# A change to a kernel

A Trainium2 kernel in Tile for eight cores. Each change is traced through the code before it is run; then its result is given, and at the end why.

## The inputs

From the reference program:

~~~python
kernel_name = 'mk_seq_preln_d1_jaxref_r8_8f780b'
~~~

The reference program's inputs, by name, type and shape, before any split over the cores:

~~~text
L0_attn_x: bfloat16 [4, 1024, 128]
L0_attn_ln_w: bfloat16 [128]
L0_attn_ln_b: bfloat16 [128]
L0_attn_wq: bfloat16 [16, 128, 8]
L0_attn_wk: bfloat16 [16, 128, 8]
L0_attn_wv: bfloat16 [16, 128, 8]
L0_attn_wo: bfloat16 [128, 128]
L0_ffn_rw: bfloat16 [8, 128]
L0_ffn_rb: bfloat16 [8]
L0_ffn_w1: bfloat16 [8, 128, 512]
L0_ffn_b1: bfloat16 [8, 512]
L0_ffn_w2: bfloat16 [8, 512, 128]
L0_ffn_b2: bfloat16 [8, 128]
L0_ffn_sw1: bfloat16 [128, 512]
L0_ffn_sb1: bfloat16 [512]
L0_ffn_sw2: bfloat16 [512, 128]
L0_ffn_sb2: bfloat16 [128]
~~~

## The kernel

This version passes the check below. Lines that stand in the diff are not repeated here, as marked.

~~~python
from concourse import mybir, bass
F32 = mybir.dt.float32
BF = mybir.dt.bfloat16
H16 = mybir.dt.float16
U32 = mybir.dt.uint32
I32 = mybir.dt.int32
ACT = mybir.ActivationFunctionType
ALU = mybir.AluOpType
AX = mybir.AxisListType
ET = mybir.EngineType
EPS = 1e-5
CAP = 512.0
SC = 1.0 / (8.0 ** 0.5)
SLO, SHI = 1e-30, 1e30
PAY = 68
def input_shard_spec():
    return {"L0_attn_x": (("core_a", "core_b"), None, None)}
def kernel(tc, ins, outs):
    nc = tc.nc
    pid = nc.partition_id()
    par = pid % 2
    V, G, PE, S = nc.vector, nc.gpsimd, nc.tensor, nc.scalar
    with tc.tile_pool(name="sb", bufs=1) as sb, \
            tc.tile_pool(name="wk", bufs=2) as wk, \
            tc.tile_pool(name="pp", bufs=4) as ppool, \
            tc.tile_pool(name="ps", bufs=1, space=bass.MemoryType.PSUM) as ps:
        xd = ins["L0_attn_x"]
        x_k = sb.tile([128, 8, 128], BF, name="x_k")
        x_o = sb.tile([128, 4, 128], BF, name="x_o")
        x_rows = xd[0]
# ... lines 31 to 45 stand in the diff
        rw_raw = sb.tile([8, 128], BF, name="rw_raw")
        nc.sync.dma_start(out=rw_raw[:], in_=ins["L0_ffn_rw"][:])
        rb_bc = sb.tile([128, 8], BF, name="rb_bc")
        nc.sync.dma_start(out=rb_bc[:], in_=ins["L0_ffn_rb"][:].rearrange("(o e) -> o e", o=1).broadcast_to([128, 8]))
        w1r = sb.tile([128, 9, 512], BF, name="w1r")
        w1l = sb.tile([128, 9, 512], BF, name="w1l")
        b1r = sb.tile([9, 512], BF, name="b1r")
        w2r = sb.tile([128, 9, 4, 128], BF, name="w2r")
        b2bc = sb.tile([128, 9, 128], BF, name="b2bc")
        nc.sync.dma_start(out=w1r[:, 0:8, :], in_=ins["L0_ffn_w1"][:].rearrange("e d f -> d e f"))
        nc.sync.dma_start(out=w1l[:, 0:8, :], in_=ins["L0_ffn_w1"][:, 127:128, :].rearrange("e o f -> o e f").broadcast_to([128, 8, 512]))
        nc.sync.dma_start(out=w1r[:, 8, :], in_=ins["L0_ffn_sw1"][:])
        nc.sync.dma_start(out=w1l[:, 8, :], in_=ins["L0_ffn_sw1"][127:128, :].broadcast_to([128, 512]))
        nc.sync.dma_start(out=b1r[0:8, :], in_=ins["L0_ffn_b1"][:])
        nc.sync.dma_start(out=b1r[8:9, :], in_=ins["L0_ffn_sb1"][:].rearrange("(o f) -> o f", o=1))
        nc.sync.dma_start(out=w2r[:, 0:8], in_=ins["L0_ffn_w2"][:].rearrange("e (p c) d -> p e c d", c=4))
        nc.sync.dma_start(out=w2r[:, 8], in_=ins["L0_ffn_sw2"][:].rearrange("(p c) d -> p c d", c=4))
# ... lines 63 to 100 stand in the diff
        x1 = sb.tile([128, 4, 128], F32, name="x1")
        uT = sb.tile([128, 512], H16, name="uT")
        mine = sb.tile([128, PAY], BF, name="mine")
# ... lines 104 to 110 stand in the diff
                V.bn_stats(st[:, i, :], x_k[:, 2 * t + i, :])
            for i in range(2):
                V.bn_aggr(mv[:, i, :], st[:, i, :])
            pw = wk.tile([128, 2], F32, name="pw")
# ... lines 115 to 120 stand in the diff
            prepd[t] = yn
        def prep_tr(t):
            yn = prepd[t]
            tp = ps.tile([128, 2, 128], H16, name="tp", tag="misc")
            for i in range(2):
                PE.transpose(tp[:, i, :], yn[:, i], id16[:])
            yT = wk.tile([128, 2, 128], H16, name="yT")
            V.tensor_scalar(yT[:], tp[:], ln_wb[:, 0:1], ln_wb[:, 1:2], ALU.mult, ALU.add)
            prepd[t] = yT
        def prep_qk(t):
            yT = prepd[t]
            kq = ps.tile([128, 2, 256], F32, name="kq", tag="acc" if t == 0 else "misc")
            yf = yT[:].rearrange("p a b -> p (a b)")
            PE.matmul(kq[:, 0, :], lhsT=wraw["q"], rhs=yf, start=True, stop=True)
            PE.matmul(kq[:, 1, :], lhsT=wraw["k"], rhs=yf, start=True, stop=True)
            QT = wk.tile([128, 128], H16, name="QT")
            V.tensor_copy(QT[:], kq[:, 0, :].rearrange("p (i two) -> p two i", two=2)[:, bass.ds(par, 1), :].rearrange("p o i -> p (o i)"))
            if t == 0:
# ... lines 139 to 150 stand in the diff
        def own_ln():
            st = wk.tile([128, 4, 6], F32, name="st4")
            mv = wk.tile([128, 4, 2], F32, name="mv4")
            for i in range(4):
                V.bn_stats(st[:, i, :], x_o[:, i, :])
            for i in range(4):
                V.bn_aggr(mv[:, i, :], st[:, i, :])
            pw = wk.tile([128, 4], F32, name="pw4")
# ... lines 159 to 181 stand in the diff
            units.append((t, 2 * t, 1, False))
            units.append((t, 2 * t + 1, 0, True))
            for kb in range(2 * t):
                units.append((t, kb, 0, False))
                units.append((t, kb, 1, False))
        def scores(u):
            t, kb, hg, half = u
            sc = ps.tile([128, 2, 512], F32, name="sc", tag="sc", bufs=3)
            for b_ in range(2):
                if half:
                    rhs = QBD[:, t, 8 * b_:8 * b_ + 8, 64:128]
                    o = sc[:, b_, :].rearrange("p (h q) -> p h q", q=64)
                else:
                    h0 = 8 * hg + 4 * b_
                    rhs = QBD[:, t, h0:h0 + 4, :]
                    o = sc[:, b_, :].rearrange("p (h q) -> p h q", q=128)
                PE.matmul(o, lhsT=KT[:, kb * 128:(kb + 1) * 128], rhs=rhs, start=True, stop=True)
            return sc
        def expo(u, sc):
# ... lines 201 to 206 stand in the diff
                return pz[t % 2]
            pv = p[:].rearrange("p (h q) -> p h q", q=128)
            if kb == 2 * t:
                V.tensor_tensor(pv[:, :, 0:64], pv[:, :, 0:64], cmask[:].unsqueeze(1).broadcast_to([128, 8, 64]), ALU.mult)
            return p
        acc = {}
        def av(u, p):
            t, kb, hg, half = u
            if "a" not in acc:
                acc["a"] = ps.tile([128, 2, 16, 16], F32, name="acc", tag="acc")
# ... lines 217 to 223 stand in the diff
            else:
                for k in range(8):
                    h = 8 * hg + k
                    PE.matmul(a[:, t % 2, h, 0:9], lhsT=p[:, k * 128:(k + 1) * 128], rhs=VA[:, kb, h, 0:9], start=False, stop=False, skip_group_check=True)
        pd = {}
        def post0(t):
            a = acc["a"]
            aS = wk.tile([128, 16, 9], F32, name="aS")
            V.tensor_copy(aS[:], a[:, t % 2, :, 0:9])
            rec = wk.tile([128, 16], F32, name="rec")
            V.reciprocal(rec[:], aS[:, :, 8])
# ... lines 235 to 240 stand in the diff
            V.scalar_tensor_tensor(ok[:], aS[:, :, 8], SHI, okl[:], ALU.is_le, ALU.mult)
            with nc.allow_low_precision("counts up to 16 are exact in bf16"):
                V.tensor_reduce(mine[:, 64 + t:65 + t], ok[:], AX.X, ALU.add)
        def post1(t):
            at = pd[t]
            atp = ps.tile([128, 128], H16, name="atp", tag="misc")
            PE.transpose(atp[:], at[:].rearrange("p h e -> p (h e)"), id16[:])
            aT = wk.tile([128, 128], H16, name="aT")
            V.tensor_copy(aT[:], atp[:])
            pd[t] = aT
        def post2(t):
            aT = pd[t]
            op = ps.tile([128, 128], F32, name="op", tag="misc")
            PE.matmul(op[:], lhsT=aT[:], rhs=wo_raw[:], start=True, stop=True)
            V.tensor_tensor(x1[:, t, :], op[:], zx[:, t, :], ALU.add)
            st = wk.tile([128, 6], F32, name="st2")
            V.bn_stats(st[:], x1[:, t, :])
            mv = wk.tile([128, 2], F32, name="mv2")
            V.bn_aggr(mv[:], st[:])
            ve = wk.tile([128, 1], F32, name="ve")
# ... lines 261 to 266 stand in the diff
        def post3(t):
            u = pd[t]
            up = ps.tile([128, 128], F32, name="up", tag="misc")
            PE.transpose(up[:], u[:], id32[:])
            u32 = wk.tile([128, 128], F32, name="u32")
            V.tensor_copy(u32[:], up[:])
            V.tensor_scalar(uT[:, t * 128:(t + 1) * 128], u32[:], m127[:, 0:1], m127[:, 1:2], ALU.mult, ALU.add)
            pd[t] = u32
        def post4(t):
            u32 = pd[t]
            lg = ps.tile([128, 8], F32, name="lg", tag="misc")
            PE.matmul(lg[:], lhsT=u32[:], rhs=rwT[:], start=True, stop=True)
            lgs = wk.tile([128, 8], F32, name="lgs")
            V.tensor_tensor(lgs[:], lg[:], rb_bc[:], ALU.add)
            mx = wk.tile([128, 8], F32, name="mx")
            V.max(mx[:], lgs[:])
            ix = wk.tile([128, 8], U32, name="ix")
            V.max_index(ix[:], mx[:], lgs[:])
            ixf = wk.tile([128, 2], F32, name="ixf")
# ... lines 286 to 371 stand in the diff
            rt = {}
            def prefix(Ebh, key):
                s1 = wk.tile([128, 8, 16], BF, name="s1")
                s1v = s1[:].rearrange("p e (b t) -> p b t e", t=4)
                for b_ in range(4):
                    V.tensor_tensor(s1v[:, b_], Ebh[:, b_, 0], Ebh[:, b_, 1], ALU.add)
                inc_ = wk.tile([128, 8, 16], BF, name="inc_")
                V.tensor_tensor_scan(inc_[:].rearrange("p e b -> p (e b)"), smask[:].rearrange("p e b -> p (e b)"),
                                     s1[:].rearrange("p e b -> p (e b)"), 0.0, ALU.mult, ALU.add)
# ... lines 381 to 387 stand in the diff
                    mm(Pv[:, b_, 0], strict_m1[:], s1v[:, b_])
                    mm(Pv[:, b_, 1], strict_m1[:], Ebh[:, b_, 1])
                    mm(Pv[:, b_, 1], incl_m1[:], Ebh[:, b_, 0])
                    mm(Pv[:, b_, 0], onesb[:], incv[:, b_])
# ... lines 392 to 403 stand in the diff
                posp = wk.tile([128, 32], F32, name="posp")
                V.tensor_reduce(posp[:], tmp[:].rearrange("p r t e -> p (r t) e"), AX.X, ALU.add)
                ovf = sb.tile([128, 32], F32, name="ovf")
                V.tensor_single_scalar(ovf[:], posp[:], CAP, op=ALU.is_ge)
                used = sb.tile([128, 8], F32, name="used")
                V.tensor_single_scalar(used[:], P1[:, 32, :], CAP, op=ALU.min)
                E2m = sb.tile([128, 32, 8], BF, name="E2m")
# ... lines 411 to 419 stand in the diff
                V.tensor_copy(e1o[:], E1[:, bass.ds(pid, 1)].rearrange("p o t e -> p (o t) e"))
                e2o = wk.tile([128, 4, 8], F32, name="e2o")
                V.tensor_copy(e2o[:], E2m[:, ow, :])
                oo = wk.tile([128, 4], F32, name="oo")
                V.tensor_copy(oo[:], ovf[:, ow])
                pu = wk.tile([128, 4, 8], F32, name="pu")
                V.tensor_tensor(pu[:], P2[:, ow, :], used[:].unsqueeze(1).broadcast_to([128, 4, 8]), ALU.add)
                V.tensor_tensor(pu[:], pu[:], e2o[:], ALU.mult)
                val = wk.tile([128, 4], F32, name="val")
                V.tensor_reduce(val[:], pu[:], AX.X, ALU.add)
                tk = wk.tile([128, 4], F32, name="tk")
                V.tensor_single_scalar(tk[:], val[:], CAP, op=ALU.is_lt)
                t2 = wk.tile([128, 4], F32, name="t2")
                V.tensor_tensor(t2[:], tk[:], oo[:], ALU.mult)
                V.tensor_tensor(M[:, :, 8], oo[:], t2[:], ALU.subtract)
                a1 = wk.tile([128, 4, 8], F32, name="a1")
                V.tensor_tensor(a1[:], e1o[:], oo[:].unsqueeze(2).broadcast_to([128, 4, 8]), ALU.mult)
# ... lines 437 to 494 stand in the diff
                    for c in range(4):
# ... lines 496 to 503 stand in the diff
~~~

## The check

Each version is built for the chip and then run in the instruction-level simulator with its race detector on. The run must end, and the outputs must be finite and agree with the reference within bounds. A version can fail by a data race, a semaphore race, a deadlock, NaN or inf, wrong values, a read of memory that it has not written, or a refusal by the build. The simulator fills memory that was never written with NaN and refuses most reads of bytes that still belong to an earlier tile. Tile gives a tile its slot at its first write; tiles of one tag take their slots in the order in which the code first writes them, while other ready work may be reordered; a deadlock over slots is found when the kernel is built. The race detector takes semaphore waits and drains, with what follows from them, as order. Queue order serves between TensorE's matmuls and transposes, except in the row-tile case below; on another engine it does not order a compute instruction's write after an earlier compute instruction's read, whatever the distance. It also counts as data races, when nothing orders them, two engines on one PSUM bank and 32-partition quadrant, reads included; two matmuls from different row tiles of one tiling mode into one bank and quadrant; and two Pool instructions in which different Q7 cores both read or both write the same 16 partitions, the cores being counted from each operand's start partition. A wait on an engine's compute instruction covers its earlier compute instructions. Most reads of SBUF or PSUM bytes last written under another tensor's name are refused, padding included.

## Change 1, to the kernel above

~~~diff
--- before.py
+++ after.py
@@ -31,15 +31,17 @@
         x_par = x_rows.rearrange("(t p two) d -> two p t d", two=2, p=128)
         x_blk = x_rows.rearrange("(k p) d -> p k d", p=128)
         nc.sync.dma_start(out=x_k[:, 0:2], in_=x_blk[:, 0:2])
+        lnwb = sb.tile([128, 2], BF, name="lnwb")
+        nc.scalar.dma_start(out=lnwb[:, 0:1], in_=ins["L0_attn_ln_w"][:].rearrange("(p o) -> p o", o=1))
+        nc.scalar.dma_start(out=lnwb[:, 1:2], in_=ins["L0_attn_ln_b"][:].rearrange("(p o) -> p o", o=1))
         wraw = {}
-        for nm, eng in (("q", nc.scalar), ("k", nc.sync), ("v", nc.scalar)):
+        for nm, eng in (("q", nc.sync), ("k", nc.scalar), ("v", nc.sync)):
             w = sb.tile([128, 16, 8], BF, name="wraw_" + nm)
             eng.dma_start(out=w[:], in_=ins["L0_attn_w" + nm][:].rearrange("h d e -> d h e"))
             wraw[nm] = w[:].rearrange("p h e -> p (h e)")
-        lnwb = sb.tile([128, 2], BF, name="lnwb")
-        nc.sync.dma_start(out=lnwb[:, 0:1], in_=ins["L0_attn_ln_w"][:].rearrange("(p o) -> p o", o=1))
-        nc.scalar.dma_start(out=lnwb[:, 1:2], in_=ins["L0_attn_ln_b"][:].rearrange("(p o) -> p o", o=1))
-        nc.sync.dma_start(out=x_k[:, 2:8], in_=x_blk[:, 2:8])
+            if nm == "k":
+                nc.sync.dma_start(out=x_k[:, 2:4], in_=x_blk[:, 2:4])
+        nc.sync.dma_start(out=x_k[:, 4:8], in_=x_blk[:, 4:8])
         nc.sync.dma_start(out=x_o[:], in_=x_par[bass.ds(par, 1)].rearrange("o p t d -> p (o t) d"))
         wo_raw = sb.tile([128, 128], BF, name="wo_raw")
         nc.sync.dma_start(out=wo_raw[:], in_=ins["L0_attn_wo"][:])
@@ -63,38 +65,57 @@
         nc.sync.dma_start(out=b2bc[:, 0:8], in_=ins["L0_ffn_b2"][:].rearrange("(o e) f -> o e f", o=1).broadcast_to([128, 8, 128]))
         nc.sync.dma_start(out=b2bc[:, 8], in_=ins["L0_ffn_sb2"][:].rearrange("(o f) -> o f", o=1).broadcast_to([128, 128]))
         mhalf = sb.tile([128, 4], F32, name="mhalf")
-        V.memset(mhalf[:], -0.5)
         jmp = sb.tile([128, 128], F32, name="jmp")
-        G.iota(jmp[:], pattern=[[1, 128]], base=0, channel_multiplier=-1, allow_small_or_imprecise_dtypes=True)
         bi = sb.tile([128, 16], F32, name="bi")
-        G.iota(bi[:], pattern=[[-8, 16]], base=0, channel_multiplier=1, allow_small_or_imprecise_dtypes=True)
         mi = sb.tile([128, 64], F32, name="mi")
-        G.iota(mi[:], pattern=[[2, 64]], base=0, channel_multiplier=-1, allow_small_or_imprecise_dtypes=True)
         iota8 = sb.tile([128, 8], F32, name="iota8")
-        G.iota(iota8[:], pattern=[[1, 8]], base=0, channel_multiplier=0, allow_small_or_imprecise_dtypes=True)
         id16 = sb.tile([128, 128], H16, name="id16")
-        V.tensor_single_scalar(id16[:], jmp[:], 0.0, op=ALU.is_equal)
         bml = sb.tile([128, 16], F32, name="bml")
-        V.tensor_single_scalar(bml[:], bi[:], 7.0, op=ALU.is_le)
         bm = sb.tile([128, 16], H16, name="bm")
-        V.scalar_tensor_tensor(bm[:], bi[:], 0.0, bml[:], ALU.is_ge, ALU.mult)
+        BM = sb.tile([128, 16, 128], H16, name="BM")
         ln_wb = sb.tile([128, 2], F32, name="ln_wb")
-        V.tensor_copy(ln_wb[:], lnwb[:])
         cm2 = sb.tile([128, 2, 64], BF, name="cm2")
-        V.tensor_single_scalar(cm2[:, 0, :], mi[:], 0.0, op=ALU.is_ge)
-        V.tensor_single_scalar(cm2[:, 1, :], mi[:], -1.0, op=ALU.is_ge)
         cmask = sb.tile([128, 64], BF, name="cmask")
-        V.tensor_copy(cmask[:], cm2[:, bass.ds(par, 1), :].rearrange("p o f -> p (o f)"))
-        zz = sb.tile([128, 256], BF, name="zz")
-        V.memset(zz[:], 0.0)
+        zz = sb.tile([128, 264], BF, name="zz")
         VA = sb.tile([128, 8, 16, 10], H16, name="VA")
-        V.memset(VA[:, :, :, 8:9], 1.0)
         pz = [sb.tile([128, 16, 128], BF, name="pz%d" % i) for i in range(2)]
-        for i in range(2):
-            V.memset(pz[i][:, :, 0:64], 0.0)
         m127 = sb.tile([128, 2], F32, name="m127")
-        V.tensor_single_scalar(m127[:, 1:2], jmp[:, 0:1], -126.5, op=ALU.is_le)
-        V.tensor_single_scalar(m127[:, 0:1], jmp[:, 0:1], -126.5, op=ALU.is_ge)
+        id32 = sb.tile([128, 128], F32, name="id32")
+        strict_m1 = sb.tile([128, 128], BF, name="strict_m1")
+        incl_m1 = sb.tile([128, 128], BF, name="incl_m1")
+        onesb = sb.tile([128, 128], BF, name="onesb")
+        smask = sb.tile([128, 8, 16], BF, name="smask")
+        def consts_a():
+            G.iota(bi[:], pattern=[[-8, 16]], base=0, channel_multiplier=1, allow_small_or_imprecise_dtypes=True)
+            G.iota(jmp[:], pattern=[[1, 128]], base=0, channel_multiplier=-1, allow_small_or_imprecise_dtypes=True)
+            G.iota(mi[:], pattern=[[2, 64]], base=0, channel_multiplier=-1, allow_small_or_imprecise_dtypes=True)
+            G.iota(iota8[:], pattern=[[1, 8]], base=0, channel_multiplier=0, allow_small_or_imprecise_dtypes=True)
+            V.memset(mhalf[:], -0.5)
+            V.memset(VA[:, :, :, 8:9], 1.0)
+            V.memset(pz[0][:, :, 0:64], 0.0)
+            V.tensor_single_scalar(bml[:], bi[:], 7.0, op=ALU.is_le)
+            V.scalar_tensor_tensor(bm[:], bi[:], 0.0, bml[:], ALU.is_ge, ALU.mult)
+            V.tensor_copy(BM[:, 0:8], bm[:, 0:8].unsqueeze(2).broadcast_to([128, 8, 128]))
+        def consts_b():
+            V.tensor_single_scalar(id16[:], jmp[:], 0.0, op=ALU.is_equal)
+        def consts_c():
+            V.tensor_copy(BM[:, 8:16], bm[:, 8:16].unsqueeze(2).broadcast_to([128, 8, 128]))
+        def consts_d():
+            V.tensor_single_scalar(cm2[:, 0, :], mi[:], 0.0, op=ALU.is_ge)
+            V.tensor_single_scalar(cm2[:, 1, :], mi[:], -1.0, op=ALU.is_ge)
+            V.tensor_copy(cmask[:], cm2[:, bass.ds(par, 1), :].rearrange("p o f -> p (o f)"))
+            V.memset(zz[:], 0.0)
+            V.memset(pz[1][:, :, 0:64], 0.0)
+        def consts_e():
+            V.tensor_single_scalar(m127[:, 1:2], jmp[:, 0:1], -126.5, op=ALU.is_le)
+            V.tensor_single_scalar(m127[:, 0:1], jmp[:, 0:1], -126.5, op=ALU.is_ge)
+            V.tensor_single_scalar(id32[:], jmp[:], 0.0, op=ALU.is_equal)
+        def consts_f():
+            G.tensor_scalar(strict_m1[:], jmp[:], 0.0, 1.0, ALU.is_gt, ALU.subtract)
+            G.tensor_scalar(incl_m1[:], jmp[:], 0.0, 1.0, ALU.is_ge, ALU.subtract)
+            G.memset(onesb[:], 1.0)
+            G.memset(smask[:], 1.0)
+            G.memset(smask[:, :, 0:1], 0.0)
         KT = sb.tile([128, 1024], H16, name="KT")
         QBD = sb.tile([128, 4, 16, 128], H16, name="QBD")
         zx = sb.tile([128, 4, 128], F32, name="zx")
@@ -104,7 +125,7 @@
         rwT = sb.tile([128, 8], F32, name="rwT")
         w1c = sb.tile([128, 9, 4, 128], H16, name="w1c")
         prepd = {}
-        def prep_ln(t):
+        def prep_lnA(t):
             st = wk.tile([128, 2, 6], F32, name="st")
             mv = wk.tile([128, 2, 2], F32, name="mv")
             for i in range(2):
@@ -115,6 +136,9 @@
             V.tensor_scalar(pw[:], mv[:, :, 1], 1.0 + EPS, EPS * EPS, ALU.mult, ALU.add)
             rs = wk.tile([128, 2], F32, name="rs")
             G.tensor_tensor(rs[:], pw[:], mhalf[:, 0:2], ALU.pow)
+            prepd[t] = (mv, rs)
+        def prep_lnB(t):
+            mv, rs = prepd[t]
             yn = wk.tile([128, 2, 128], H16, name="yn")
             for i in range(2):
                 V.tensor_scalar(yn[:, i], x_k[:, 2 * t + i, :], mv[:, i, 0:1], rs[:, i:i + 1], ALU.subtract, ALU.mult)
@@ -139,12 +163,13 @@
                 S.copy(KT[:, t * 256:(t + 1) * 256], kq[:, 1, :])
             else:
                 V.tensor_copy(KT[:, t * 256:(t + 1) * 256], kq[:, 1, :])
-            for hf in range(2):
-                V.tensor_tensor(QBD[:, t, 8 * hf:8 * hf + 8, :], QT[:].unsqueeze(1).broadcast_to([128, 8, 128]),
-                                bm[:, 8 * hf:8 * hf + 8].unsqueeze(2).broadcast_to([128, 8, 128]), ALU.mult)
+            qts[t] = QT
+        qts = {}
+        def qbd(t, h0, h1):
+            V.tensor_tensor(QBD[:, t, h0:h1, :], qts[t][:].unsqueeze(1).broadcast_to([128, h1 - h0, 128]), BM[:, h0:h1, :], ALU.mult)
         def prep_v(t):
             yT = prepd[t]
-            vp = ps.tile([128, 2, 128], F32, name="vp", tag="misc")
+            vp = ps.tile([128, 2, 128], F32, name="vp", tag="acc" if t == 0 else "misc")
             for j in range(2):
                 PE.matmul(vp[:, j, :], lhsT=yT[:, j, :], rhs=wraw["v"], start=True, stop=True)
             V.tensor_copy(VA[:, 2 * t:2 * t + 2, :, 0:8], vp[:].rearrange("p j (h e) -> p j h e", e=8))
@@ -159,23 +184,27 @@
             V.tensor_scalar(pw[:], mv[:, :, 1], EPS, None, ALU.add)
             rs = wk.tile([128, 4], F32, name="rs4")
             G.tensor_tensor(rs[:], pw[:], mhalf[:], ALU.pow)
-            for t in range(4):
-                zt = wk.tile([128, 128], F32, name="zt")
-                G.tensor_scalar(zt[:], x_o[:, t, :], mv[:, t, 0:1], rs[:, t:t + 1], ALU.subtract, ALU.mult)
-                G.tensor_tensor(zx[:, t, :], zt[:], x_o[:, t, :], ALU.add)
+            own["mv"], own["rs"] = mv, rs
+        own = {}
+        def own_z(t):
+            mv, rs = own["mv"], own["rs"]
+            zt = wk.tile([128, 128], F32, name="zt")
+            G.tensor_scalar(zt[:], x_o[:, t, :], mv[:, t, 0:1], rs[:, t:t + 1], ALU.subtract, ALU.mult)
+            G.tensor_tensor(zx[:, t, :], zt[:], x_o[:, t, :], ALU.add)
         def rw_prep():
             idb = sb.tile([8, 8], BF, name="idb")
             V.tensor_copy(idb[:], id16[0:8, 0:8])
             rp = ps.tile([128, 8], BF, name="rp", tag="misc")
             PE.transpose(rp[:], rw_raw[:], idb[:])
             V.tensor_copy(rwT[:], rp[:])
-        def w1_prep():
-            b1h = sb.tile([9, 4, 128], H16, name="b1h")
-            G.tensor_copy(b1h[:], b1r[:].rearrange("e (f c) -> e c f", c=4))
-            for e in range(9):
-                G.tensor_tensor(w1c[:, e], w1r[:, e, :].rearrange("p (f c) -> p c f", c=4),
-                                w1l[:, e, :].rearrange("p (f c) -> p c f", c=4), ALU.subtract)
-            nc.sync.dma_start(out=w1c[127:128].rearrange("p e c f -> p e (c f)"), in_=b1h[:].rearrange("e c f -> e (c f)"))
+        b1h = sb.tile([9, 4, 128], H16, name="b1h")
+        def w1_prep(e):
+            G.tensor_tensor(w1c[:, e], w1r[:, e, :].rearrange("p (f c) -> p c f", c=4),
+                            w1l[:, e, :].rearrange("p (f c) -> p c f", c=4), ALU.subtract)
+            if e == 0:
+                G.tensor_copy(b1h[:], b1r[:].rearrange("e (f c) -> e c f", c=4))
+            if e == 8:
+                nc.sync.dma_start(out=w1c[127:128].rearrange("p e c f -> p e (c f)"), in_=b1h[:].rearrange("e c f -> e (c f)"))
         units = []
         for t in range(4):
             units.append((t, 2 * t, 0, False))
@@ -201,6 +230,9 @@
             t, kb, hg, half = u
             p = ppool.tile([128, 1024], BF, name="p")
             S.activation(p[:], sc[:].rearrange("p a b -> p (a b)"), ACT.Exp, scale=SC)
+            return p
+        def mask(u, p):
+            t, kb, hg, half = u
             if half:
                 V.tensor_tensor(pz[t % 2][:, :, 64:128], p[:].rearrange("p (h q) -> p h q", q=64),
                                 cmask[:].unsqueeze(1).broadcast_to([128, 16, 64]), ALU.mult)
@@ -217,7 +249,7 @@
             a = acc["a"]
             if t not in acc:
                 acc[t] = True
-                PE.matmul(a[:, t % 2].rearrange("p a b -> p (a b)"), lhsT=zz[:, 0:128], rhs=zz[:], start=True, stop=False, skip_group_check=True)
+                PE.matmul(a[:, t % 2].rearrange("p a b -> p (a b)"), lhsT=zz[:, 0:128], rhs=zz[:, 0:256], start=True, stop=False, skip_group_check=True)
             if half:
                 for h in range(16):
                     PE.matmul(a[:, t % 2, h, 0:9], lhsT=p[:, h, :], rhs=VA[:, kb, h, 0:9], start=False, stop=False, skip_group_check=True)
@@ -235,6 +267,10 @@
             at = wk.tile([128, 16, 8], H16, name="at")
             V.tensor_tensor(at[:], aS[:, :, 0:8], rec[:].unsqueeze(2).broadcast_to([128, 16, 8]), ALU.mult)
             pd[t] = at
+            aSd[t] = aS
+        aSd = {}
+        def guard(t):
+            aS = aSd[t]
             okl = wk.tile([128, 16], F32, name="okl")
             V.tensor_single_scalar(okl[:], aS[:, :, 8], SLO, op=ALU.is_ge)
             ok = wk.tile([128, 16], F32, name="ok")
@@ -261,6 +297,9 @@
             V.tensor_scalar(ve[:], mv[:, 1:2], EPS, None, ALU.add)
             rs = wk.tile([128, 1], F32, name="rs2")
             G.tensor_tensor(rs[:], ve[:], mhalf[:, 0:1], ALU.pow)
+            pd[t] = (mv, rs)
+        def post2b(t):
+            mv, rs = pd[t]
             u = wk.tile([128, 128], F32, name="u")
             V.tensor_scalar(u[:], x1[:, t, :], mv[:, 0:1], rs[:], ALU.subtract, ALU.mult)
             pd[t] = u
@@ -286,86 +325,123 @@
             V.tensor_copy(ixf[:], ix[:, 0:2])
             V.tensor_tensor(mine[:, 16 * t:16 * t + 16].rearrange("p (s e) -> p s e", s=2), iota8[:].unsqueeze(1).broadcast_to([128, 2, 8]),
                             ixf[:].unsqueeze(2).broadcast_to([128, 2, 8]), ALU.is_equal)
-        id32 = sb.tile([128, 128], F32, name="id32")
-        with tc.manual_schedule(engines={ET.PE, ET.Activation}):
-            prep_ln(0)
+        with tc.manual_schedule():
+            consts_a()
+            prep_lnA(0)
+            consts_b()
+            V.tensor_copy(ln_wb[:], lnwb[:])
+            prep_lnB(0)
             prep_tr(0)
             prep_qk(0)
-            scs = {0: scores(units[0]), 1: scores(units[1])}
+            qbd(0, 0, 4)
+            qbd(0, 4, 8)
+            scs = {0: scores(units[0])}
+            prep_lnA(1)
+            consts_c()
+            qbd(0, 8, 16)
+            scs[1] = scores(units[1])
             prep_v(0)
-            prep_ln(1)
+            prep_lnB(1)
             prep_tr(1)
-            V.tensor_single_scalar(id32[:], jmp[:], 0.0, op=ALU.is_equal)
+            consts_d()
             first = {t: min(i for i, u in enumerate(units) if u[0] == t) for t in range(4)}
             side = {}
             def at_iter(n, f, *a):
                 side.setdefault(n, []).append((f, a))
             at_iter(0, prep_qk, 1)
+            at_iter(0, qbd, 1, 0, 8)
             at_iter(1, prep_v, 1)
-            at_iter(1, own_ln)
-            at_iter(2, w1_prep)
-            for t in (2, 3):
-                n0 = first[t] - (7 if t == 2 else 9)
-                at_iter(n0, prep_ln, t)
-                at_iter(n0 + 2, prep_tr, t)
-                at_iter(n0 + 3, prep_qk, t)
-                at_iter(n0 + 4, prep_v, t)
-            at_iter(first[1] + 4, rw_prep)
-            for t in range(3):
-                n0 = first[t + 1] + (3 if t == 0 else 2)
-                for i, f in enumerate((post0, post1, post2, post3, post4)):
-                    at_iter(n0 + (0, 1, 2, 4, 5)[i], f, t)
+            at_iter(1, qbd, 1, 8, 16)
+            at_iter(2, prep_lnA, 2)
+            at_iter(2, rw_prep)
+            at_iter(2, own_ln)
+            at_iter(3, own_z, 0)
+            at_iter(3, prep_lnB, 2)
+            at_iter(4, prep_tr, 2)
+            at_iter(4, post0, 0)
+            at_iter(5, prep_qk, 2)
+            at_iter(6, post1, 0)
+            at_iter(6, qbd, 2, 0, 8)
+            at_iter(7, prep_v, 2)
+            at_iter(7, consts_e)
+            at_iter(8, post2, 0)
+            at_iter(9, post2b, 0)
+            at_iter(9, qbd, 2, 8, 16)
+            at_iter(10, post3, 0)
+            at_iter(11, post4, 0)
+            at_iter(10, own_z, 1)
+            at_iter(11, prep_lnA, 3)
+            at_iter(12, prep_lnB, 3)
+            at_iter(12, guard, 0)
+            at_iter(11, post0, 1)
+            at_iter(12, post1, 1)
+            at_iter(13, post2, 1)
+            at_iter(14, post2b, 1)
+            at_iter(14, prep_tr, 3)
+            at_iter(15, post3, 1)
+            at_iter(16, prep_qk, 3)
+            at_iter(17, qbd, 3, 0, 8)
+            at_iter(18, qbd, 3, 8, 16)
+            at_iter(18, prep_v, 3)
+            at_iter(17, post4, 1)
+            at_iter(19, guard, 1)
+            at_iter(18, own_z, 2)
+            at_iter(22, post0, 2)
+            at_iter(23, post1, 2)
+            at_iter(24, post2, 2)
+            at_iter(25, post2b, 2)
+            at_iter(26, post3, 2)
+            at_iter(27, post4, 2)
+            at_iter(28, guard, 2)
+            at_iter(27, own_z, 3)
+            at_iter(29, consts_f)
+            for e, n in enumerate((4, 5, 9, 14, 16, 17, 19, 20, 22)):
+                at_iter(n, w1_prep, e)
             N = len(units)
             prev = None
             for n, u in enumerate(units):
                 p = expo(u, scs.pop(n))
                 if n + 2 < N:
                     scs[n + 2] = scores(units[n + 2])
+                for f, a in side.get(n, []):
+                    f(*a)
+                pm = mask(u, p)
                 if prev is not None:
                     av(*prev)
-                for f, a in side.get(n, []):
-                    f(*a)
-                prev = (u, p)
+                prev = (u, pm)
             av(*prev)
             M = sb.tile([128, 4, 9], F32, name="M")
-            NEV = 6
             ysb = {}
             hsd = {}
-            def ffn_hA(e):
-                hs = wk.tile([128, 4, 384], BF, name="hs", bufs=3)
-                for cp in range(2):
+            def ffn_hA(e, cps=(0, 1)):
+                if e not in hsd:
+                    hsd[e] = wk.tile([128, 4, 384], BF, name="hs", bufs=3)
+                hs = hsd[e]
+                for cp in cps:
                     sc = ps.tile([128, 2, 512], F32, name="sc", tag="sc", bufs=3)
                     for c in range(2):
                         PE.matmul(sc[:, c, 0:384], lhsT=w1c[:, e, 2 * cp + c, :], rhs=uT[:, 0:384], start=True, stop=True)
                     S.activation(hs[:, 2 * cp:2 * cp + 2, :], sc[:, :, 0:384], ACT.Gelu)
-                hsd[e] = hs
-            def ffn_yA(e):
+            yps = {}
+            def ymm(e):
                 hs = hsd.pop(e)
                 y = ps.tile([128, 3, 128], F32, name="y", tag="acc")
                 for k in range(3):
                     for c in range(4):
                         PE.matmul(y[:, k, :], lhsT=hs[:, c, k * 128:(k + 1) * 128], rhs=w2r[:, e, c, :], start=(c == 0), stop=(c == 3))
+                yps[e] = y
+            def yev(e):
                 yy = sb.tile([128, 3, 128], F32, name="ysb%d" % e)
-                V.tensor_tensor(yy[:], y[:], b2bc[:, e].unsqueeze(1).broadcast_to([128, 3, 128]), ALU.add)
+                V.tensor_tensor(yy[:], yps.pop(e)[:], b2bc[:, e].unsqueeze(1).broadcast_to([128, 3, 128]), ALU.add)
                 ysb[e] = yy
-            def combA(e):
-                for t in range(3):
-                    V.scalar_tensor_tensor(x1[:, t, :], ysb[e][:, t, :], M[:, t, e:e + 1], x1[:, t, :], ALU.mult, ALU.add)
+            def comb(e, t):
+                V.scalar_tensor_tensor(x1[:, t, :], ysb[e][:, t, :], M[:, t, e:e + 1], x1[:, t, :], ALU.mult, ALU.add)
             every = sb.tile([128, 8, PAY], BF, name="every")
             def exchange():
                 with tc.collective(replica_groups=[list(range(8))], shared_outs=[every[:]], sems=1) as cc:
                     (recv,) = cc.sems
                     inc = cc.remote_dma_broadcast_einops(every[:], mine[:], remote_sem=recv, repeat="R p f -> S p R f")
                     cc.wait_inc(recv, inc, acquire=[every[:]])
-            strict_m1 = sb.tile([128, 128], BF, name="strict_m1")
-            G.tensor_scalar(strict_m1[:], jmp[:], 0.0, 1.0, ALU.is_gt, ALU.subtract)
-            incl_m1 = sb.tile([128, 128], BF, name="incl_m1")
-            G.tensor_scalar(incl_m1[:], jmp[:], 0.0, 1.0, ALU.is_ge, ALU.subtract)
-            onesb = sb.tile([128, 128], BF, name="onesb")
-            G.memset(onesb[:], 1.0)
-            smask = sb.tile([128, 8, 16], BF, name="smask")
-            G.memset(smask[:], 1.0)
-            G.memset(smask[:, :, 0:1], 0.0)
             ev5 = every[:, :, 0:64].rearrange("p r (t s e) -> p r t s e", t=4, s=2)
             E1 = ev5[:, :, :, 0, :]
             E2 = ev5[:, :, :, 1, :]
@@ -381,7 +457,7 @@
                 incv = inc_[:].rearrange("p e (b t) -> p b t e", t=4)
                 P = ps.tile([128, 33, 8], F32, name="P" + key, tag="misc")
                 Pv = P[:, 0:32, :].rearrange("p (b h t) e -> p b h t e", b=4, h=2)
-                PE.matmul(P[:].rearrange("p a e -> p (a e)"), lhsT=zz[:, 0:128], rhs=zzw[:], start=True, stop=False, skip_group_check=True)
+                PE.matmul(P[:].rearrange("p a e -> p (a e)"), lhsT=zz[:, 0:128], rhs=zz[:], start=True, stop=False, skip_group_check=True)
                 def mm(out, lhsT, rhs):
                     PE.matmul(out, lhsT=lhsT, rhs=rhs, start=False, stop=False, skip_group_check=True)
                 for b_ in range(4):
@@ -392,12 +468,11 @@
                     mm(Pv[:, b_, 1], onesb[:], incv[:, b_])
                 mm(P[:, 32, :], onesb[:], inc_[:, :, 15])
                 rt["P" + key] = P
-            zzw = sb.tile([128, 264], BF, name="zzw")
-            G.memset(zzw[:], 0.0)
             def bh(x):
                 return x.rearrange("p (b h) t e -> p b h t e", h=2)
-            def route1():
+            def route1a():
                 prefix(bh(E1), "1")
+            def route1b():
                 P1 = rt["P1"]
                 tmp = wk.tile([128, 8, 4, 8], F32, name="tmp")
                 V.tensor_tensor(tmp[:], P1[:, 0:32, :].rearrange("p (r t) e -> p r t e", t=4), E1, ALU.mult)
@@ -411,9 +486,10 @@
                 V.tensor_tensor(E2m[:].rearrange("p (r t) e -> p r t e", t=4), E2,
                                 ovf[:].rearrange("p (r t) -> p r t", t=4).unsqueeze(3).broadcast_to([128, 8, 4, 8]), ALU.mult)
                 rt.update(ovf=ovf, used=used, E2m=E2m)
-            def route2():
+            def route2a():
+                prefix(rt["E2m"][:].rearrange("p (b h t) e -> p b h t e", b=4, h=2), "2")
+            def route2b():
                 ovf, used, E2m = rt["ovf"], rt["used"], rt["E2m"]
-                prefix(E2m[:].rearrange("p (b h t) e -> p b h t e", b=4, h=2), "2")
                 P2 = rt["P2"]
                 ow = bass.ds(pid * 4, 4)
                 e1o = wk.tile([128, 4, 8], F32, name="e1o")
@@ -437,58 +513,18 @@
                 V.tensor_tensor(a1[:], e1o[:], a1[:], ALU.subtract)
                 V.tensor_tensor(e2o[:], e2o[:], t2[:].unsqueeze(2).broadcast_to([128, 4, 8]), ALU.mult)
                 V.tensor_tensor(M[:, :, 0:8], a1[:], e2o[:], ALU.add)
-            post0(3)
-            ffn_hA(0)
-            post1(3)
-            post2(3)
-            ffn_hA(1)
-            ffn_yA(0)
-            post3(3)
-            post4(3)
-            exchange()
-            ffn_hA(2)
-            ffn_yA(1)
-            ffn_hA(3)
-            ffn_yA(2)
-            route1()
-            ffn_hA(4)
-            ffn_yA(3)
-            route2()
-            ffn_hA(5)
-            ffn_yA(4)
-            for e in range(5):
-                combA(e)
-            for e in range(6, 9):
-                ffn_hA(e)
-                ffn_yA(e - 1)
-                combA(e - 1)
-            ffn_yA(8)
-            combA(8)
             odst = outs[0][:].rearrange("b (t p h) d -> t p b (h d)", t=4, h=2)
-            def gather(t0, nt):
-                outt = sb.tile([128, nt, 128], BF, name="out%d" % t0)
-                V.tensor_copy(outt[:], x1[:, t0:t0 + nt, :])
-                al = [sb.tile([128, 8, 128], BF, name="all%d" % (t0 + i)) for i in range(nt)]
-                with tc.collective(replica_groups=[list(range(8))], shared_outs=[a[:] for a in al], sems=1) as cc:
+            def gather(t):
+                outt = sb.tile([128, 128], BF, name="out%d" % t)
+                V.tensor_copy(outt[:], x1[:, t, :])
+                al = sb.tile([128, 8, 128], BF, name="all%d" % t)
+                with tc.collective(replica_groups=[list(range(8))], shared_outs=[al[:]], sems=1) as cc:
                     (recv,) = cc.sems
-                    inc = 0
-                    for i in range(nt):
-                        inc += cc.remote_dma_broadcast_einops(al[i][:], outt[:, i, :], remote_sem=recv, repeat="R p f -> S p R f")
-                    cc.wait_inc(recv, inc, acquire=[a[:] for a in al])
-                for i in range(nt):
-                    nc.sync.dma_start(out=odst[t0 + i], in_=al[i][:].rearrange("p (b h) d -> p b (h d)", h=2))
-            gather(0, 3)
-            y_prev = None
-            def ffn_yB(e, ne, hs):
-                y = ps.tile([128, 2, 128], F32, name="yB", tag=("acc", "misc")[(e // 2) % 2])
-                for k in range(ne):
-                    for c in range(4):
-                        PE.matmul(y[:, k, :], lhsT=hs[:, k, c, :], rhs=w2r[:, e + k, c, :], start=(c == 0), stop=(c == 3))
-                yy = wk.tile([128, 2, 128], F32, name="yyB")
-                V.tensor_tensor(yy[:, 0:ne], y[:, 0:ne], b2bc[:, e:e + ne], ALU.add)
-                for k in range(ne):
-                    V.scalar_tensor_tensor(x1[:, 3, :], yy[:, k, :], M[:, 3, e + k:e + k + 1], x1[:, 3, :], ALU.mult, ALU.add)
-            for e in range(0, 9, 2):
+                    inc = cc.remote_dma_broadcast_einops(al[:], outt[:], remote_sem=recv, repeat="R p f -> S p R f")
+                    cc.wait_inc(recv, inc, acquire=[al[:]])
+                nc.sync.dma_start(out=odst[t], in_=al[:].rearrange("p (b h) d -> p b (h d)", h=2))
+            hB, yB = {}, {}
+            def ffn_hB(e):
                 ne = min(2, 9 - e)
                 sc = ps.tile([128, 2, 512], F32, name="sc", tag="sc", bufs=3)
                 for k in range(ne):
@@ -496,8 +532,70 @@
                         PE.matmul(sc[:, k, c * 128:(c + 1) * 128], lhsT=w1c[:, e + k, c, :], rhs=uT[:, 384:512], start=True, stop=True)
                 hs = wk.tile([128, 2, 4, 128], BF, name="hsB", bufs=3)
                 S.activation(hs[:, 0:ne].rearrange("p a c f -> p a (c f)"), sc[:, 0:ne, :], ACT.Gelu)
-                if y_prev is not None:
-                    ffn_yB(*y_prev)
-                y_prev = (e, ne, hs)
-            ffn_yB(*y_prev)
-            gather(3, 1)
+                hB[e] = hs
+            def ymmB(e):
+                ne = min(2, 9 - e)
+                y = ps.tile([128, 2, 128], F32, name="yB", tag=("misc", "acc")[(e // 2) % 2])
+                hs = hB.pop(e)
+                for k in range(ne):
+                    for c in range(4):
+                        PE.matmul(y[:, k, :], lhsT=hs[:, k, c, :], rhs=w2r[:, e + k, c, :], start=(c == 0), stop=(c == 3))
+                yB[e] = y
+            def combB(e):
+                ne = min(2, 9 - e)
+                yy = wk.tile([128, 2, 128], F32, name="yyB")
+                V.tensor_tensor(yy[:, 0:ne], yB.pop(e)[:, 0:ne], b2bc[:, e:e + ne], ALU.add)
+                for k in range(ne):
+                    V.scalar_tensor_tensor(x1[:, 3, :], yy[:, k, :], M[:, 3, e + k:e + k + 1], x1[:, 3, :], ALU.mult, ALU.add)
+            post0(3)
+            ffn_hA(0)
+            post1(3)
+            guard(3)
+            post2(3)
+            ffn_hA(1)
+            ymm(0)
+            post2b(3)
+            post3(3)
+            yev(0)
+            ffn_hA(2, (0,))
+            post4(3)
+            exchange()
+            ffn_hA(2, (1,))
+            ymm(1)
+            yev(1)
+            ffn_hA(3)
+            ymm(2)
+            yev(2)
+            route1a()
+            ffn_hA(4)
+            ymm(3)
+            yev(3)
+            route1b()
+            route2a()
+            ffn_hA(5)
+            ymm(4)
+            yev(4)
+            route2b()
+            for e in range(6, 9):
+                ffn_hA(e)
+                ymm(e - 1)
+                yev(e - 1)
+                for ee in ((0, 1), (2, 3), (4, 5))[e - 6]:
+                    for t in range(3):
+                        comb(ee, t)
+            ffn_hB(0)
+            ymm(8)
+            yev(8)
+            for t in range(3):
+                for e in range(6, 9):
+                    comb(e, t)
+                gather(t)
+                ffn_hB(2 + 2 * t)
+                ymmB(2 * t)
+                combB(2 * t)
+            ffn_hB(8)
+            ymmB(6)
+            combB(6)
+            ymmB(8)
+            combB(8)
+            gather(3)
~~~

### Trace

1. The diff in order:
 - Input DMAs move between queues. `x_k` is now loaded as 0:2, 2:4 and 4:8, and `lnwb` is loaded ahead of `wraw`.
 - Constants move into `consts_a` to `consts_f`. New `BM` is [128,16,128] H16, `zz` grows to 264 columns, and `id32` and the routing masks are allocated early.
 - `prep_ln` splits into `prep_lnA` and `prep_lnB`. QBD writing becomes `qbd(t, h0, h1)`, reading `qts` and `BM`.
 - `vp` for t=0 uses tag "acc". `own_z` and `w1_prep(e)` become per item.
 - `mask` splits from `expo`, `guard` from `post0`, and `post2b` from `post2`.
 - `tc.manual_schedule()` now has no engine list, and side work has new iteration numbers. Within an iteration the order is `expo`, `scores`, sides, `mask`, `av(prev)`.
 - FFN functions split into `ymm`, `yev`, `comb`, `ymmB` and `combB`. Routes split into a and b, and `gather` runs per t.

2. Loads. `x_k` blocks 2:4 and 4:8 together cover the old 2:8. `lnwb` columns 0 and 1 are both loaded before `V.tensor_copy(ln_wb[:], lnwb[:])`. All three `wraw` entries are loaded. These bytes are covered.

3. Constants.
 - `consts_a` writes `bi`, `jmp`, `mi`, `iota8`, `mhalf`, `bm` and `BM[:, 0:8]`. `consts_b` writes `id16` before `prep_tr(0)`.
 - `consts_c` writes `BM[:, 8:16]` before `qbd(0, 8, 16)`.
 - `consts_d` writes `cmask`, `zz` and `pz[1]` before the loop. The first user of `zz` is `av` in iteration 1.
 - `consts_e` at iteration 7 writes `id32` and `m127`, ahead of `post3(0)` at 10.
 - `consts_f` at 29 precedes `route1a`.
 Every constant has its writer ahead of its first reader.

4. PSUM tags. Could a tile's later reader sit behind the next tile of the same one-buffer tag?
 - "acc": `kq`(0) is read inside `prep_qk(0)` and `vp`(0) inside `prep_v(0)`. The accumulator is first written by `av` in iteration 1 and last read in `post0(3)`. Then each `ymm(e)` is followed by `yev(e)` before the next `ymm`.
 - "misc": every prep and post tile is written and read in one function. `P1` spans `route1a` to `route1b`, with only "sc" and "acc" tiles between. `P2` comes after the last P1 read, and its own reads are in `route2b`.
 - `yB` alternates misc, acc, misc, acc, misc, each evacuated by its `combB` at once.
 No slot cycle appears.

5. Two-buffer `wk` tiles. `aS`(0) lives from iteration 4 to `guard` at 12, `aS`(1) from 11 to 19, and `aS`(2) from 22, so at most two are live. `yT`(2) lives 4 to 7 and `yT`(3) 14 to 18. `QT`(1) ends at iteration 1 and `QT`(2) begins at 5. `mv4` and `rs4` are allocated once. `hs` for e=2 is held in `hsd` across both half calls, with three buffers. These counts fit.

6. Unit numbering, needed for the rest. t=0 has three units: (0,0,0), (0,0,1) and (0,1,half), indices 0 to 2. t=1 has 3+4 = 7, indices 3 to 9. t=2 has 3+8 = 11, indices 10 to 20. t=3 has 3+12 = 15, indices 21 to 35. So N = 36.

7. Does `post0` follow all of its accumulation? `av` for unit n is issued at the end of iteration n+1. Unit 2 is done in iteration 3, and `post0(0)` is at 4. Unit 9 is done in 10, with `post0(1)` at 11. Unit 20 is done in 21, with `post0(2)` at 22. The zeroing matmul for the next t comes at the end of iterations 4, 11 and 22, after the sides. The PSUM page of the Trainium skill says a first matmul clears the bits of the whole bank but not its data. No earlier group is still open at those points, so the shared bank holds.

8. Does `scores` find QBD and KT written? The loop calls `scs[n + 2] = scores(units[n + 2])` before `for f, a in side.get(n, [])`, so side work of iteration n is later than the scores of unit n+2.
 - Unit 0 (heads 0:8): `qbd(0,0,4)` and `qbd(0,4,8)` precede it. Unit 1 (heads 8:16): `qbd(0,8,16)` precedes it.
 - Unit 3 = (1,2,0) is scored in iteration 1. `prep_qk(1)` and `qbd(1,0,8)` are in iteration 0. Written.
 - Unit 4 = (1,2,1) is scored in iteration 2. `qbd(1,8,16)` is in iteration 1. Written.
 - Unit 10 = (2,4,0) is scored in iteration 8. `prep_qk(2)` is at 5 and `qbd(2,0,8)` at 6. Written.
 - Unit 11 = (2,4,1) is scored in iteration 9. `hg` = 1 gives `h0 = 8 * hg + 4 * b_` = 8 and 12, so the matmuls read `QBD[:, 2, 8:16, :]`. Its only writer is `at_iter(9, qbd, 2, 8, 16)`, a side of iteration 9, issued after those scores.
 - Unit 21 = (3,6,0) is scored in iteration 19, unit 22 in 20. `qbd` for t=3 is at 17 and 18. Written.

9. Can anything close the unit 11 case? No other line writes heads 8 to 15 of t=2. QBD is a single `sb` tile with no memset. Dependencies come from program order, so the matmul read is recorded first and the later `qbd` becomes a write after a read. The engine order cannot rescue it. The bytes, 8 heads × 128 × 2 = 2048 per partition, are unwritten when unit 11's matmuls stream them. They hold the simulator's NaN fill, on every core.

10. Remaining places. VA for t=2 is written at 7, before `av` of unit 10 at 11; for t=3 at 18, before 22. `w1_prep` ends at 22, ahead of `ffn_hA`. `guard(3)` and `post4(3)` precede `exchange()`. `comb(ee, t)` runs after `route2b` has written M. These hold.

11. Weighing: one fault stands, certain on every schedule: the scores of unit 11 read half of QBD's t=2 block before its writer. Slots and build rules show nothing earlier. The run should be expected to stop on, or be poisoned by, a read of never-written SBUF. Since the cause is that read, it is forecast as such, with NaN as the other name it could be reported under.

Verdict before the run: it reads memory that it has not written, or goes out of bounds (chance of passing: 4 in 100).

### Result

The version read memory that it had not written, or went out of bounds.

~~~text
concourse.bass_interp.WorkerFailure: Worker process crashed during simulation: 1 (exit code 1), 2 (exit code 1), 3 (exit code 1), 4 (exit code 1), 5 (exit code 1), 6 (exit code 1), 7 (exit code 1), 8 (exit code 1)
Worker 1 raised RuntimeError: Attempt to read data for sbuf tensor QBD_172 (id: 43) accessed memory that's uninitialized
(The other workers' errors are in this exception's `raised`, and on stderr.)
~~~

## Trying a fix

Steps 8 and 9 found this fault: the `QBD_172` of Worker 1's message is `QBD`, whose t=2 heads 8 to 15 are scored for unit 11 in iteration 9, ahead of `at_iter(9, qbd, 2, 8, 16)`. The writer has to be a side of iteration 8 or earlier.

~~~diff
--- before.py
+++ after.py
@@ -367,5 +367,5 @@
             at_iter(8, post2, 0)
             at_iter(9, post2b, 0)
-            at_iter(9, qbd, 2, 8, 16)
+            at_iter(8, qbd, 2, 8, 16)
             at_iter(10, post3, 0)
             at_iter(11, post4, 0)
~~~

In iteration 8 the scores read only heads 0 to 7 of t=2; the sides then write heads 8 to 15, before iteration 9 scores unit 11. `QT` for t=2 exists since iteration 5 and its next write is at 5 plus 11, so two buffers suffice. Space is unchanged. The other blocks, `VA`, `zx` and the constants are written ahead of their readers. A later race or slot fault hidden by the early stop is the main risk. Chance of passing: 86 in 100.

The patched version passed the check.

The run confirms that issuing `qbd(2, 8, 16)` before unit 11's scores cures the fault; the patched version was not run on a chip. "Has to be a side of iteration 8 or earlier" is too strict: a call in iteration 9 ahead of `scores` would also precede the read. Sides of iterations 5 (after `prep_qk`) to 7 would serve too. The split is kept; the write only moves into iteration 8, behind `post2(0)`.

## Why change 1 failed

Dependencies are taken from program order: a read traced before its writer takes no dependency on that writer, and the later write is only ordered behind the read. Before the change `prep_qk(2)` wrote both halves of the block itself, at iteration `first[2] - 7 + 3` = 6. On a chip (not run) the matmuls would take whatever those bytes held, so unit 11's scores could be wrong in all eight heads.

The trace in hindsight. Steps 8 and 9 decided it, and the unit counts in step 6 recount right: 3, 7, 11 and 15, N = 36. Step 7 holds in "No earlier group is still open at those points": in iteration 11 the sides issue `post0(1)`, and unit 10's `av` follows with the t=2 clear, when t=1 has ended. Step 11 offered NaN as another name; the result shows that the simulator refuses the read itself. The patched version differs only in one iteration number, so the closures in steps 3 to 7 and 10 met no contrary result in the check.

To carry over. When hand-placed side work feeds a loop that issues scores two units ahead, compare each writer's iteration with the iteration that issues its first read, and at equal numbers look at which of the two the loop body issues first.
